# A change to a kernel

A Trainium2 kernel in raw Bass. Each change is traced through the code before it is run; then its result is given, and at the end why.

## The inputs

From the reference program:

~~~python
kernel_name = 'mk_lm_tower_d1_tok_ids1024_r4_8096b7'
~~~

The reference program's inputs, by name, type and shape:

~~~text
x: int32 [32, 128]
L0_tok_emb_W: float32 [256, 64]
L0_tok_emb_b: float32 [256]
L0_tok_Wq: float32 [256, 256]
L0_tok_bq: float32 [256]
L0_tok_Wk: float32 [256, 256]
L0_tok_bk: float32 [256]
L0_tok_Wv: float32 [256, 256]
L0_tok_bv: float32 [256]
L0_tok_Wo: float32 [256, 256]
L0_tok_bo: float32 [256]
L0_attn_Wq: float32 [256, 256]
L0_attn_Wk: float32 [256, 256]
L0_attn_Wv: float32 [256, 256]
L0_attn_Wbeta: float32 [256, 16]
L0_attn_Wg: float32 [256, 256]
L0_attn_Wout: float32 [256, 256]
L0_attn_ln_g: float32 [256]
L0_attn_ln_b: float32 [256]
L0_ffn_gate_w: float32 [32, 256]
L0_ffn_gate_b: float32 [32]
L0_ffn_w1: float32 [32, 257, 1024]
L0_ffn_w2: float32 [32, 1025, 256]
~~~

## The kernel

This version passes the check below. Parts that the changes do not touch are left out, as marked.

~~~python
import concourse.bass as bass
from concourse import mybir
from contextlib import ExitStack
F32 = mybir.dt.float32
I32 = mybir.dt.int32
ALU = mybir.AluOpType
ACT = mybir.ActivationFunctionType
AX = mybir.AxisListType
P = 128
B, T = 32, 128
E, C = 256, 64
H, D = 16, 16
X, HID, TOPK = 32, 1024, 8
KT = E // P
PAIRS = B // 2
HP = H // 2
GB = P // H
GROUPS = B // GB
ROWS = D
RT = ROWS * T
QB = P // X
QUADS = B // QB
NPROJ = 4 * E + H
HT = HID // P
EPS = 1e-5
BIG = 1e30
START = 16
class Chain:
    def __init__(self, eng, sem):
        self.eng, self.sem, self.base, self.k, self.i, self.per, self.first = eng, sem, 0, 0, None, 0, 0
# ... lines 31 to 34 left out
    def link(self, ins):
        self.k += 1
        ins.then_inc(self.sem, 1)
        self.eng.wait_ge(self.sem, self.value())
# ... lines 39 to 43 left out
def tower(nc, a, out):
    with ExitStack() as life:
        sems = {}
        fresh = []
        def sem(name):
            assert name not in sems, name
            sems[name] = life.enter_context(nc.semaphore(name))
            if "chain" not in name:
                fresh.append(sems[name])
            return sems[name]
        def sb(ctx, name, shape, dt=F32, side=None):
            return ctx.enter_context(nc.sbuf_tensor(name, shape, dt, **({"side": side} if side else {})))
        def pb(ctx, name, width):
            return ctx.enter_context(nc.psum_tensor(name, [P, width], F32))
        def start(sp):
            for s in fresh:
                sp.sem_inc(s, START)
            fresh.clear()
        m = {"start": start}
        m["rec_in"] = nc.dram_tensor("rec_in", [4, B, E, T], F32, kind="Internal").ap()
# ... lines 64 to 74 stand in the diff
        with ExitStack() as mid:
            recurrence(nc, m, sem, lambda n, s, d=F32: sb(mid, n, s, d), lambda n, w: pb(mid, n, w))
        for name, shape in (("h2", [P, B, E]), ("picked", [P, QUADS, T]), ("merged", [P, KT, X, B]),
                            ("b1_sb", [X, HID]), ("b2_sb", [X, E])):
            m[name] = sb(life, name, shape)
# ... lines 80 to 91 stand in the diff
        combine(nc, m, sem, out)
def row_statistics(nc, ch, six, mean, var, tmp):
    ch.link(nc.vector.tensor_tensor(mean, six[:, :, 1], six[:, :, 4], ALU.add))
    ch.link(nc.vector.tensor_scalar(mean, mean, 0.5, None, ALU.mult))
    ch.link(nc.vector.tensor_tensor(tmp, six[:, :, 1], mean, ALU.subtract))
    ch.link(nc.vector.tensor_tensor(tmp, tmp, tmp, ALU.mult))
    ch.link(nc.vector.tensor_tensor(var, six[:, :, 2], six[:, :, 5], ALU.add))
    ch.link(nc.vector.scalar_tensor_tensor(var, var, 1.0 / E, tmp, ALU.mult, ALU.add))
def inverse_root(nc, ch, x, y, t):
    ch.link(nc.vector.tensor_scalar(t.bitcast(I32), x.bitcast(I32), 1, None, ALU.logical_shift_right))
    ch.link(nc.vector.tensor_scalar(y.bitcast(I32), t.bitcast(I32), -1.0, float(0x5F3759DF), ALU.mult, ALU.add))
    for _ in range(3):
        ch.link(nc.vector.scalar_tensor_tensor(t, y, -0.5, y, ALU.mult, ALU.mult))
        ch.link(nc.vector.tensor_tensor(t, t, x, ALU.mult))
        ch.link(nc.vector.scalar_tensor_tensor(y, t, 1.5, y, ALU.add, ALU.mult))
def bcast_rows(vec, parts=P):
    return vec.partition_broadcast(parts)
def token_attention(nc, a, m, sem, sb):
    ident, onehot, h_tab = m["ident"], m["onehot"], m["h_tab"]
# ... lines 111 to 116 left out
    tok = sb("tok", [P, PAIRS, T], I32)
# ... lines 118 to 122 left out
    cnt = sb("cnt", [P, PAIRS])
    cnt_diag = sb("cnt_diag", [P, PAIRS, C])
    cnt1 = sb("cnt1", [P, PAIRS, C])
    logc = sb("logc", [P, PAIRS, C])
# ... lines 127 to 133 left out
    score = sb("score", [P, H, C])
    stats6 = sb("stats6", [P, PAIRS, 6])
    m["cnt"], m["stats6"], m["same_half"] = cnt, stats6, same_half
    with ExitStack() as ctx:
# ... lines 138 to 170 left out
        def _(pool):
            pch = Chain(pool, sem("p_chain0"))
            pch.link(nc.gpsimd.memset(ident[:], 0.0))
            pch.link(nc.gpsimd.affine_select(out=ident[:], in_=ident[:], compare_op=ALU.not_equal, fill=1.0,
# ... lines 175 to 178 left out
            pch.link(nc.gpsimd.memset(m["mhalf"][:], -0.5))
# ... lines 180 to 190 left out
            nc.gpsimd.tensor_tensor(ident64[:], ident[:, 0:C], ident[:, C:P], ALU.add).then_inc(masks, 1)
        @block.vector
        def _(dve):
# ... lines 194 to 203 left out
            ch.link(nc.vector.reduce_sum(cnt[:], onehot[:], AX.X))
            nc.vector.tensor_tensor(cnt_diag[:], ident64[:].unsqueeze(1).broadcast_to([P, PAIRS, C]),
                                    cnt[:].unsqueeze(2).broadcast_to([P, PAIRS, C]), ALU.mult).then_inc(c_dg, 1)
            dve.wait_ge(q_mm, START + 1)
            for k in range(KT):
                last = nc.vector.tensor_scalar(q_t[:, k], ps[4][:, k * P:(k + 1) * P], bqk[:, 0, k:k + 1],
                                               float(D) ** -0.5, ALU.add, ALU.mult)
# ... lines 211 to 214 left out
            for k in range(KT):
                last = nc.vector.tensor_tensor(k_heads[:, k], k_t[:, k].unsqueeze(1).broadcast_to([P, GB, C]),
                                               col_head[:].unsqueeze(2).broadcast_to([P, GB, C]), ALU.mult)
# ... lines 218 to 220 left out
            half = row_half[:].unsqueeze(1)
            nc.vector.tensor_tensor(v_pair[:, :, 0:2 * D].rearrange("p g (s d) -> p g s d", d=D),
                                    v_tab[:].rearrange("p (g s d) -> p g s d", s=2, d=D),
                                    half.unsqueeze(3).broadcast_to([P, HP, 2, D]), ALU.mult)
            ch.link(nc.vector.tensor_copy(v_pair[:, :, 2 * D:], half.broadcast_to([P, HP, 2])))
            ch.link(nc.vector.tensor_tensor(base[:], ps[5][:, E:2 * E], bo_b[:], ALU.add))
            dve.wait_ge(c_mm, START + 1)
            for k in range(2):
                sl = slice(k * PAIRS // 2, (k + 1) * PAIRS // 2)
# ... lines 230 to 234 left out
            ch.link(nc.vector.scalar_tensor_tensor(logc[:], cnt_diag[:], BIG, logc[:], ALU.mult, ALU.add))
        @block.tensor
        def _(pe):
            pe.wait_ge(masks, START + 1)
            for n in range(4):
                pe.wait_ge(ld_w, START + 16 * 4)
                for ki in range(KT):
                    for ko in range(KT):
                        last = nc.tensor.transpose(ps[n][:, ki * E + ko * P:ki * E + (ko + 1) * P],
                                                   w_nat[:, n, ko, ki * P:(ki + 1) * P], ident[:])
# ... lines 245 to 259 left out
            for k in range(KT):
                last = nc.tensor.transpose(ps[5][:, E + k * P:E + (k + 1) * P], emb_t[:, k], ident[:])
            last.then_inc(e_tp, 1)
            pe.wait_ge(c_dg, START + 1)
            for k in range(2):
                last = nc.tensor.matmul(ps[6 + k][:], same_half[:],
                                        cnt_diag[:, k * PAIRS // 2:(k + 1) * PAIRS // 2].rearrange("p r c -> p (r c)"),
# ... lines 267 to 273 left out
    with ExitStack() as ctx:
        def sbx(n, s):
            return ctx.enter_context(nc.sbuf_tensor(n, s, F32))
        logit = [sbx(f"logit{i}", [P, H, C]) for i in range(2)]
        prob = [sbx(f"prob{i}", [P, H * C]) for i in range(2)]
        prob_t = [sbx(f"prob_t{i}", [P, HP, P]) for i in range(2)]
        top = [sbx(f"top{i}", [P, H]) for i in range(2)]
# ... lines 281 to 285 left out
        ps_t = [ctx.enter_context(nc.psum_tensor(f"ps_t{i}", [P, HP * P], F32)) for i in range(2)]
# ... lines 287 to 294 left out
        TURNS = PAIRS // 2
# ... lines 296 to 299 left out
        def _(pool):
            with nc.gpsimd.Fori(0, TURNS) as i:
                for s in range(2):
                    pool.wait_ge(ex_ok[s], START + i)
                    nc.gpsimd.tensor_tensor(logit[s][:], score[:],
                                            logc[:, bass.ds(2 * i + s, 1)].broadcast_to([P, H, C]), ALU.add)\
                        .then_inc(sc_ok[s], 1)
        @block.vector
        def _(dve):
# ... lines 309 to 314 left out
            def finish(i, s):
# ... lines 316 to 318 left out
                nc.vector.tensor_tensor(cx[s][:].rearrange("p (g s d) -> p g s d", s=2, d=D),
                                        c[:, :, 0:2 * D].rearrange("p g (s d) -> p g s d", d=D),
                                        rden[s][:].unsqueeze(3).broadcast_to([P, HP, 2, D]),
                                        ALU.mult).then_inc(cx_ok[s], 1)
            def output(i, s, r):
# ... lines 324 to 327 left out
                nc.vector.tensor_copy(h_tab[:, bass.ds(r, 1)], yrow[s][:].unsqueeze(1)).then_inc(y_ok[s], 1)
# ... lines 329 to 344 left out
        def _(act):
# ... lines 346 to 350 left out
            def copy_prob(i, s):
                act.wait_ge(pt_mm[s], START + i + 1)
                act.wait_ge(cx_mm[s], START + i)
                nc.scalar.copy(prob_t[s][:].rearrange("p g c -> p (g c)"), ps_t[s][:]).then_inc(pt_ok[s], 1)
# ... lines 355 to 413 left out
def recurrent_inputs(nc, a, m, sem, sb):
    ident, onehot, h_tab, g_tab, mhalf = m["ident"], m["onehot"], m["h_tab"], m["g_tab"], m["mhalf"]
# ... lines 416 to 428 left out
    with ExitStack() as ctx:
# ... lines 430 to 440 left out
        def _(dve):
# ... lines 442 to 445 left out
            nc.vector.tensor_tensor(wm[:, 0], wn[:], mean_r, ALU.mult).then_inc(w_ok, 1)
# ... lines 447 to 451 left out
            nc.vector.tensor_tensor(wm[:, 1], wn[:], ex2[:], ALU.mult).then_inc(w_ok, 1)
            dve.wait_ge(sum_mm, START + 2)
            nc.vector.tensor_scalar(varb[:], ps[:, 1, 0:PAIRS], EPS, None, ALU.add).then_inc(pow_in, 1)
# ... lines 455 to 460 left out
        def _(pool):
            pool.wait_ge(pow_in, START + 1)
            nc.gpsimd.tensor_tensor(rstd_b[:], varb[:], mhalf[:, 0:PAIRS], ALU.pow).then_inc(pow_ok, 1)
            pool.wait_ge(pow_in, START + 2)
            nc.gpsimd.tensor_tensor(rstd_1[:], var1[:], mhalf[:, 0:PAIRS], ALU.pow).then_inc(pow_ok, 1)
        @block.tensor
        def _(pe):
            for n in range(2):
                pe.wait_ge(w_ok, START + n + 1)
                nc.tensor.matmul(ps[:, n, 0:PAIRS], same_half[:], wm[:, n], start=True, stop=True).then_inc(sum_mm, 1)
    with ExitStack() as ctx:
        def sbx(n, s):
            return ctx.enter_context(nc.sbuf_tensor(n, s, F32))
# ... lines 474 to 495 left out
        TURNS = PAIRS // 2
        @block.vector
        def _(dve):
            ch = Chain(dve, sem("v_chain3"))
            def rows(i, s, r):
# ... lines 501 to 504 left out
                nc.vector.tensor_scalar(x1[s][:].unsqueeze(1), h, mean_1[:, bass.ds(r, 1)], rstd_1[:, bass.ds(r, 1)],
                                        ALU.subtract, ALU.mult).then_inc(x_ok[s], 1)
# ... lines 507 to 540 left out
        def _(pool):
            with nc.gpsimd.Fori(0, TURNS) as i:
                for s in range(2):
                    pool.wait_ge(f_mm[s], START + i)
                    nc.gpsimd.tensor_copy(hot[s][:].unsqueeze(1), onehot[:, bass.ds(2 * i + s, 1)]).then_inc(hot_ok[s], 1)
        @block.scalar
        def _(act):
# ... lines 548 to 577 left out
            with nc.scalar.Fori(2, TURNS) as t:
                step(t)
            step(TURNS, new=False)
            step(TURNS + 1, new=False, old=False)
        @block.tensor
        def _(pe):
            def transpose_rows(i, s):
                pe.wait_ge(x_ok[s], START + i + 1)
                pe.wait_ge(sg_ok[s], START + i)
                for k in range(KT):
                    last = nc.tensor.transpose(ps_x[s][:, k * P:(k + 1) * P], x1[s][:, k * P:(k + 1) * P], ident[:])
                last.then_inc(xt_mm[s], 1)
            def project(i, s):
# ... lines 591 to 593 left out
                for dst, lo, n in ((ps_qk[:], 0, 2 * E), (ps_vg[:], 2 * E, 2 * E), (ps_x[s][:, E:E + H], 4 * E, H)):
                    for k in range(KT):
                        last = nc.tensor.matmul(dst, x1_t[s][:, k], w_all[:, k, lo:lo + n],
                                                start=k == 0, stop=k == KT - 1)
                last.then_inc(pj_mm[s], 1)
            def to_positions(i, s):
# ... lines 600 to 602 left out
                for j in range(4):
                    for k in range(KT):
                        for q in range(2):
                            rows = slice(q * C, (q + 1) * C)
# ... lines 607 to 623 left out
            with nc.tensor.Fori(2, TURNS) as t:
                step(t)
            step(TURNS, new=False)
            step(TURNS + 1, new=False, old=False)
        @block.sync
        def _(sp):
            m["start"](sp)
            dst = rec_in.rearrange("j b (k p) t -> j b p k t", p=P)
            with nc.sync.Fori(0, TURNS) as i:
                for s in range(2):
                    sp.wait_ge(f_ok[s], START + i + 1)
                    for q in range(2):
                        for j in range(4):
                            sp.dma_start(dst[j][bass.ds(4 * i + 2 * s + q, 1)].rearrange("b p k t -> (b p) k t"),
                                         feat[s][:, q, j]).then_inc(f_st[s], 16)
            for s in range(2):
                sp.wait_ge(f_st[s], START + 128 * TURNS)
def recurrence(nc, m, sem, sb, pb):
    ident, rec_in, rec_out = m["ident"], m["rec_in"], m["rec_out"]
# ... lines 643 to 657 left out
    with ExitStack() as ctx:
# ... lines 659 to 663 left out
        src = rec_in.rearrange("j (g b) (h i) t -> g (b h) j (i t)", b=GB, h=H)
        NF = D // 2 + 1
        def part(par, j, lo, hi):
            return inp[:, bass.ds(par, 1), j, lo * T:hi * T].rearrange("p o n -> p (o n)")
        @block.sync
        def _(sp):
# ... lines 670 to 672 left out
            with nc.sync.Fori(1, GROUPS) as g:
# ... lines 674 to 676 left out
                for j in range(4):
                    sp.dma_start(inp[:, bass.ds(g % 2, 1), j], src[bass.ds(g, 1), :, j].rearrange("g p n -> p g n"))\
                        .then_inc(ld_g, 16)
                sp.wait_ge(o_ok, START + g)
                sp.dma_start(rec_out.rearrange("(g b) (h i) t -> g (b h) (i t)", b=GB, h=H)[bass.ds(g - 1, 1)]
                             .rearrange("g p n -> (g p) n"), osb[:]).then_inc(o_st, 16)
            sp.wait_ge(o_ok, START + GROUPS)
            sp.dma_start(rec_out.rearrange("(g b) (h i) t -> g (b h) (i t)", b=GB, h=H)[GROUPS - 1], osb[:])\
# ... lines 685 to 687 left out
        def _(pool):
            with nc.gpsimd.Fori(0, GROUPS) as g:
                pool.wait_ge(ld_g, START + g * 64 + 64)
                for c in range(N):
                    pool.wait_ge(upd_free, START + g * N + c + 1)
                    for lo, hi, off in pieces(shift(c)):
                        last = nc.gpsimd.tensor_tensor(upd[c % 2][:, lo * T:hi * T], part(g % 2, 3, lo, hi),
                                                       part(g % 2, 1, lo + off, hi + off), ALU.mult)
                    last.then_inc(upd_ok, 1)
        @block.scalar
        def _(act):
# ... lines 699 to 703 left out
            def factors(g, which):
                for f in which:
# ... lines 706 to 708 left out
                    nc.scalar.activation(ps_a[:, 0:rows * T].rearrange("p (i t) -> p i t", t=T)[:, :, 1:],
                                         prod[:, 0:rows * T].rearrange("p (i t) -> p i t", t=T)[:, :, 1:],
                                         ACT.Copy, bias=1.0, scale=-1.0).then_inc(fac_ok, 1)
            factors(0, range(NF))
            with nc.scalar.Fori(1, GROUPS) as g:
# ... lines 714 to 718 left out
        def _(dve):
            ch = Chain(dve, sem("v_chain4"))
            ch.link(nc.vector.memset(ps_a[:].rearrange("p (i t) -> p i t", t=T)[:, :, 0], 0.0))
            dve.sem_inc(upd_free, 2)
            dve.sem_inc(a_zero, 1)
            def products(g, f):
# ... lines 725 to 727 left out
                for lo, hi, off in pieces(f):
                    if lo < rows:
                        last = nc.vector.tensor_tensor(prod[:, lo * T:hi * T], part(g % 2, 2, lo, hi),
                                                       part(g % 2, 1, lo + off, hi + off), ALU.mult)
                last.then_inc(prod_ok, 1)
            with nc.vector.Fori(0, GROUPS) as g:
                dve.wait_ge(ld_g, START + g * 64 + 64)
                products(g, 0)
                for c, (d, mirrored) in enumerate(chunks):
# ... lines 737 to 749 left out
                    for lo, hi, f0 in runs:
                        ins = nc.vector.tensor_tensor_scan(state[:, lo * T:hi * T],
                                                           ps_a[:, f0 * T:(f0 + hi - lo) * T],
                                                           upd[c % 2][:, lo * T:hi * T], 0.0, ALU.mult, ALU.add)
# ... lines 754 to 756 left out
                    for lo, hi, off in pieces(shift(c)):
                        ins = nc.vector.tensor_tensor(read[c % 2][:, lo * T:hi * T], state[:, lo * T:hi * T],
                                                      part(g % 2, 0, lo + off, hi + off), ALU.mult)
                    ins.then_inc(read_ok, 1)
        @block.tensor
        def _(pe):
            pe.sem_inc(read_free, 2)
            with nc.tensor.Fori(0, GROUPS) as g:
                pe.wait_ge(o_ok, START + g)
                for c in range(N):
                    pe.wait_ge(read_ok, START + g * N + c + 1)
                    for n in range(4):
                        last = nc.tensor.matmul(ps_o[:, n * 512:(n + 1) * 512], ident[:],
# ... lines 770 to 772 left out
def recurrent_outputs(nc, a, m, sem, sb, replace_tables):
    ident, onehot, h_tab, g_tab, mhalf = m["ident"], m["onehot"], m["h_tab"], m["g_tab"], m["mhalf"]
    h2, picked, merged, rec_out = m["h2"], m["picked"], m["merged"], m["rec_out"]
    w_out = sb("w_out", [P, KT, E])
    lng, lnb = sb("lng", [P, E]), sb("lnb", [P, E])
# ... lines 778 to 786 stand in the diff
    idle = sb("idle", [P, TOPK])
# ... lines 788 to 794 stand in the diff
    lg = sb("lg_q", [P, T])
    nmx = sb("nmx", [P, 1])
    den = sb("den", [P, 1])
    rden = sb("rden_q", [P, 1])
    pr = sb("pr", [P, T])
    top8 = sb("top8", [P, TOPK])
    rep = sb("rep", [P, T])
    mask = sb("mask", [P, T])
    pm = sb("pm", [P, T])
    pm_t = sb("pm_t", [P, P])
    with ExitStack() as ctx:
        ps_a = ctx.enter_context(nc.psum_tensor("pq_a", [P, QB, E], F32))
        ps_g = ctx.enter_context(nc.psum_tensor("pq_g", [P, QB, E], F32))
        ps_z = ctx.enter_context(nc.psum_tensor("pq_z", [P, QB, E], F32))
        ps_h = ctx.enter_context(nc.psum_tensor("pq_h", [P, QB, E], F32))
        names = ("o_ld", "o_w", "o_gwt", "o_gwt_ok", "o_hot", "o_at", "o_gt", "o_zn", "o_z", "o_zt",
                 "o_ztok", "o_h", "o_hc", "o_x", "o_xt", "o_xtok", "o_lg", "o_nm", "o_ex", "o_pm", "o_pt", "o_ptok",
# ... lines 812 to 818 stand in the diff
        pch, ch = Chain(nc.gpsimd, sem("p_chain1")), Chain(nc.vector, sem("v_chain5"))
# ... lines 820 to 826 stand in the diff
                sp.wait_ge(o_at, START + i)
                for j in range(QB):
                    sp.dma_start(ao[:, j], src[:, bass.ds(QB * i + j, 1)].rearrange("p b k t -> p (b k) t"))\
                        .then_inc(o_ld, 16)
        def scalar_head(act):
            act.dma_start(w_out[:], a["L0_attn_Wout"].rearrange("(k p) o -> p k o", p=P)).then_inc(o_w, 16)
            act.dma_start(lng[:], bcast_rows(a["L0_attn_ln_g"])).then_inc(o_w, 16)
            act.dma_start(lnb[:], bcast_rows(a["L0_attn_ln_b"])).then_inc(o_w, 16)
            act.dma_start(gw[:], a["L0_ffn_gate_w"]).then_inc(o_w, 16)
# ... lines 836 to 843 stand in the diff
        def scalar_program(act, tail):
            def copy_x2(i):
                act.wait_ge(o_xt, START + i + 1)
                nc.scalar.copy(x2_t[:].rearrange("p j k c -> p (j k c)"), ps_z[:].rearrange("p j e -> p (j e)"))\
                    .then_inc(o_xtok, 1)
# ... lines 849 to 852 left out
            def copy_picks(i):
                act.wait_ge(o_pt, START + i + 1)
                nc.scalar.copy(pm_t[:], ps_g[:, 1, 0:P]).then_inc(o_ptok, 1)
            def copy_merged(i):
                act.wait_ge(o_mm, START + i + 1)
                for k in range(KT):
                    ins = nc.scalar.copy(merged[:, k, :, bass.ds(QB * i, QB)],
                                         ps_g[:, 2, k * P:(k + 1) * P].rearrange("p (j x) -> p x j", j=QB))
                ins.then_inc(o_mc, 1)
            def copy_z(i):
                act.wait_ge(o_zt, START + i + 1)
                nc.scalar.copy(z_t[:].rearrange("p j k c -> p (j k c)"), ps_z[:].rearrange("p j e -> p (j e)"))\
                    .then_inc(o_ztok, 1)
            def copy_h2(i):
                act.wait_ge(o_h, START + i + 1)
                nc.scalar.copy(h2[:, bass.ds(QB * i, QB)], ps_h[:]).then_inc(o_hc, 1)
            def entries(i):
                act.wait_ge(o_h, START + i)
                for s in range(2):
                    rows = slice(s * C, (s + 1) * C)
                    nc.scalar.copy(hot[rows, s::2], onehot[rows, bass.ds(2 * i, 2)])
                nc.scalar.copy(gq[:], g_tab[:, bass.ds(2 * i, 2)]).then_inc(o_hot, 1)
                nc.scalar.copy(hq[:], h_tab[:, bass.ds(2 * i, 2)]).then_inc(o_hot, 1)
# ... lines 876 to 897 left out
            with nc.scalar.Fori(2, QUADS) as t:
                step(t)
        def gpsimd_program(pool, tail):
            def root(n, i):
                pool.wait_ge(o_bn[n], START + i + 1)
                nc.gpsimd.tensor_tensor(rs[:, n], ve[:, n], mhalf[:, 0:QB], ALU.pow).then_inc(o_pow[n], 1)
            def scale(i):
                pool.wait_ge(o_zn, START + i + 1)
                pch.link(nc.gpsimd.tensor_tensor(z[:], z[:], lng[:].unsqueeze(1).broadcast_to([P, QB, E]), ALU.mult))
                nc.gpsimd.tensor_tensor(z[:], z[:], lnb[:].unsqueeze(1).broadcast_to([P, QB, E]), ALU.add)\
                    .then_inc(o_zs, 1)
            def keep_picks(i):
                pool.wait_ge(o_pm, START + i + 1)
                nc.gpsimd.tensor_copy(picked[:, bass.ds(i, 1)], pm[:].unsqueeze(1)).then_inc(o_pmc, 1)
# ... lines 912 to 926 left out
            with nc.gpsimd.Fori(2, QUADS) as t:
# ... lines 928 to 930 left out
        def vector_program(dve, tail):
# ... lines 932 to 934 left out
                ch.link(last)
                row_statistics(nc, ch, bn[:], mean[:, n], ve[:, n], tmp[:])
                nc.vector.tensor_scalar(ve[:, n], ve[:, n], EPS, None, ALU.add).then_inc(o_bn[n], 1)
            def normalise(i):
# ... lines 939 to 945 stand in the diff
                last.then_inc(o_zn, 1)
# ... lines 947 to 954 stand in the diff
                dve.wait_ge(o_pow[1], START + i + 1)
                dve.wait_ge(o_mm, START + i)
                for j in range(QB):
                    last = nc.vector.tensor_scalar(x2[:, j], ps_h[:, j], mean[:, 1, j:j + 1], rs[:, 1, j:j + 1],
                                                   ALU.subtract, ALU.mult)
                last.then_inc(o_x, 1)
            def pick(i):
                dve.wait_ge(o_lg, START + i + 1)
                ch.link(nc.vector.tensor_scalar(lg[:], ps_g[:, 0, 0:T], gb[:, 0:1], None, ALU.add))
                nc.vector.tensor_reduce(nmx[:], lg[:], AX.X, ALU.max, negate=True).then_inc(o_nm, 1)
                dve.wait_ge(o_ex, START + i + 1)
                ch.link(nc.vector.reciprocal(rden[:], den[:]))
                ch.link(nc.vector.tensor_scalar(pr[:], pr[:], rden[:, 0:1], None, ALU.mult))
# ... lines 968 to 974 left out
                nc.vector.tensor_tensor(pm[:], pr[:], mask[:], ALU.mult).then_inc(o_pm, 1)
# ... lines 976 to 991 left out
            with nc.vector.Fori(2, QUADS) as t:
# ... lines 993 to 995 left out
        def tensor_head(pe):
            pe.wait_ge(o_w, START + 16 * 8)
            for k in range(KT):
                last = nc.tensor.transpose(ps_z[:, 0, k * X:(k + 1) * X], gw[:, k * P:(k + 1) * P], ident[0:X, 0:X])
            last.then_inc(o_gwt, 1)
            pe.wait_ge(o_gwt_ok, START + 1)
        def tensor_program(pe, tail):
            def transpose_in(i):
                pe.wait_ge(o_ld, START + 64 * i + 64)
                pe.wait_ge(o_zn, START + i)
                for j in range(QB):
                    for k in range(KT):
                        last = nc.tensor.transpose(ps_a[:, j, k * P:(k + 1) * P], ao[:, j, k], ident[:])
                last.then_inc(o_at, 1)
            def gates(i, older):
                pe.wait_ge(o_hot, START + 2 * i + 1)
                pe.wait_ge(o_z, START + i)
                pe.wait_ge(o_mc, START + older)
                for j in range(QB):
                    last = nc.tensor.matmul(ps_g[:, j], hot[:, j], gq[:, j // 2], start=True, stop=True)
                last.then_inc(o_gt, 1)
            def transpose_z(i, older):
                pe.wait_ge(o_z, START + i + 1)
# ... lines 1019 to 1025 stand in the diff
                pe.wait_ge(o_hot, START + 2 * i + 2)
                pe.wait_ge(o_x, START + i)
                for j in range(QB):
                    nc.tensor.matmul(ps_h[:, j], hot[:, j], hq[:, j // 2], start=True, stop=False)
                    for k in range(KT):
                        last = nc.tensor.matmul(ps_h[:, j], z_t[:, j, k], w_out[:, k], start=False, stop=k == KT - 1)
                last.then_inc(o_h, 1)
            def transpose_x2(i):
                pe.wait_ge(o_x, START + i + 1)
                pe.wait_ge(o_ztok, START + i + 1)
                for j in range(QB):
                    for k in range(KT):
                        last = nc.tensor.transpose(ps_z[:, j, k * P:(k + 1) * P], x2[:, j, k * P:(k + 1) * P], ident[:])
                last.then_inc(o_xt, 1)
            def logits(i):
                pe.wait_ge(o_xtok, START + i + 1)
                for j in range(QB):
                    for k in range(KT):
                        last = nc.tensor.matmul(ps_g[j * X:(j + 1) * X, 0, 0:T], gw_t[:, k], x2_t[:, j, k],
                                                start=k == 0, stop=k == KT - 1)
                last.then_inc(o_lg, 1)
            def merge(i):
                pe.wait_ge(o_pm, START + i + 1)
                nc.tensor.transpose(ps_g[:, 1, 0:P], pm[:], ident[:]).then_inc(o_pt, 1)
                pe.wait_ge(o_ptok, START + i + 1)
                for j in range(QB):
                    for k in range(KT):
                        last = nc.tensor.matmul(ps_g[:, 2, k * P + j * X:k * P + (j + 1) * X],
                                                x2[:, j].rearrange("t (p k) -> t k p", k=KT)[:, k],
                                                pm_t[:, j * X:(j + 1) * X], start=True, stop=True)
# ... lines 1056 to 1078 left out
            with nc.tensor.Fori(2, QUADS) as t:
# ... lines 1080 to 1094 left out
                def _(dve):
                    vector_program(dve, tail)
                @block.tensor
                def _(pe):
                    tensor_program(pe, tail)
# ... lines 1100 to 1116 stand in the diff
    with ExitStack() as ctx:
        ps_1 = [ctx.enter_context(nc.psum_tensor(f"ps_1{s}", [P, HID], F32)) for s in range(2)]
# ... lines 1119 to 1146 stand in the diff
                    sp.dma_start(exp_out[:, bass.ds(QB * q + j, 1)].rearrange("b x e -> b (x e)"),
# ... lines 1148 to 1157 stand in the diff
            sp.wait_ge(eo_st, START + 16 * QB * TURNS * 2)
        @block.vector
# ... lines 1160 to 1203 stand in the diff
        def sbx(n, s):
            return ctx.enter_context(nc.sbuf_tensor(n, s, F32))
        oq = sbx("oq", [P, QUADS, E])
        res = [sbx(f"res{s}", [P, QB, E]) for s in range(2)]
        ps_o = [ctx.enter_context(nc.psum_tensor(f"ps_fo{j}", [P, 512], F32)) for j in range(QB)]
# ... lines 1209 to 1215 left out
        TURNS = QUADS // 2
        @block.sync
        def _(sp):
            m["start"](sp)
            src = exp_out.rearrange("(q j) x e -> (j x) q e", j=QB)
            for h in range(2):
                quads = slice(h * QUADS // 2, (h + 1) * QUADS // 2)
# ... lines 1223 to 1225 left out
        def _(pe):
            for q in range(QUADS):
# ... lines 1228 to 1231 left out
                for j in range(QB):
                    rows = slice(j * X, (j + 1) * X)
# ... lines 1234 to 1236 left out
        def _(dve):
            with nc.vector.Fori(0, TURNS) as i:
                for s in range(2):
                    dve.wait_ge(f_mm[s], START + i + 1)
                    dve.wait_ge(f_out[s], START + 16 * i)
                    for j in range(QB):
                        last = nc.vector.tensor_tensor(res[s][:, bass.ds(j, 1)], psx[s][j][:, 0:E].unsqueeze(1),
                                                       h2[:, bass.ds(2 * QB * i + QB * s + j, 1)], ALU.add)
                    last.then_inc(f_add[s], 1)
        @block.scalar
        def _(act):
            dst = out.rearrange("(q j) t e -> q t j e", j=QB)
            with nc.scalar.Fori(0, TURNS) as i:
                for s in range(2):
                    act.wait_ge(f_add[s], START + i + 1)
                    act.dma_start(dst[bass.ds(2 * i + s, 1)].rearrange("q t j e -> (q t) j e"), res[s][:])\
                        .then_inc(f_out[s], 16)
            for s in range(2):
                act.wait_ge(f_out[s], START + 16 * TURNS)
_INS = ["x", "L0_tok_emb_W", "L0_tok_emb_b", "L0_tok_Wq", "L0_tok_bq", "L0_tok_Wk", "L0_tok_bk", "L0_tok_Wv",
        "L0_tok_bv", "L0_tok_Wo", "L0_tok_bo", "L0_attn_Wq", "L0_attn_Wk", "L0_attn_Wv", "L0_attn_Wbeta",
        "L0_attn_Wg", "L0_attn_Wout", "L0_attn_ln_g", "L0_attn_ln_b", "L0_ffn_gate_w", "L0_ffn_gate_b",
        "L0_ffn_w1", "L0_ffn_w2"]
def kernel(**inputs):
# ... lines 1261 to 1270 left out
    out = nc.dram_tensor("out_dram", (B, T, E), _mybir.dt.float32, kind="ExternalOutput").ap()
# ... lines 1272 to 1274 left out
~~~

## The check

Each version is built for the chip and then run in the instruction-level simulator with its race detector on. The run must end, and the outputs must be finite and agree with the reference within bounds. A version can fail by a data race, a semaphore race, a deadlock, NaN or inf, wrong values, a read of memory that it has not written, or a refusal by the build. The simulator fills memory that was never written with NaN and refuses most reads of bytes that still belong to an earlier tile.

## Change 1, to the kernel above

~~~diff
--- before.py
+++ after.py
@@ -64,11 +64,11 @@
         m["rec_out"] = nc.dram_tensor("rec_out", [B, E, T], F32, kind="Internal").ap()
         m["exp_out"] = nc.dram_tensor("exp_out", [B, X, E], F32, kind="Internal").ap()
         m["ident"] = sb(life, "ident", [P, P])
+        m["mhalf"] = sb(life, "mhalf", [P, PAIRS])
         tables = life.enter_context(ExitStack())
         m["h_tab"] = sb(tables, "h_tab", [P, PAIRS, E], side="right")
         m["g_tab"] = sb(tables, "g_tab", [P, PAIRS, E], side="right")
         m["onehot"] = sb(tables, "onehot", [P, PAIRS, T], side="right")
-        m["mhalf"] = sb(tables, "mhalf", [P, 2 * H], side="right")
         with ExitStack() as front:
             token_attention(nc, a, m, sem, lambda n, s, d=F32: sb(front, n, s, d))
             recurrent_inputs(nc, a, m, sem, lambda n, s, d=F32: sb(front, n, s, d))
@@ -80,12 +80,14 @@
         weights = life.enter_context(ExitStack())
         m["w1_sb"] = [sb(weights, "w1_sb0", [P, QB, KT, HID])]
         m["w2_sb"] = [sb(weights, "w2_sb0", [P, QB, HT, E])]
+        m["ao"] = sb(tables, "ao", [P, QB, KT, T], side="right")
+        m["gq"] = sb(tables, "gq", [P, 2, E], side="right")
         with ExitStack() as mid:
             def replace_tables():
                 tables.close()
                 m["w1_sb"].append(sb(weights, "w1_sb1", [P, QB, KT, HID], side="right"))
+                m["w2_sb"].append(sb(weights, "w2_sb1", [P, QB, HT, E], side="right"))
             recurrent_outputs(nc, a, m, sem, lambda n, s, d=F32: sb(mid, n, s, d), replace_tables)
-        m["w2_sb"].append(sb(weights, "w2_sb1", [P, QB, HT, E]))
         with ExitStack() as last:
             experts(nc, a, m, sem, lambda n, s, d=F32: sb(last, n, s, d))
         weights.close()
@@ -778,9 +780,9 @@
     gw = sb("gw", [X, E])
     gw_t = sb("gw_t", [P, KT, X])
     gb = sb("gb", [P, 1])
-    ao = sb("ao", [P, QB, KT, T])
     hot = sb("hot_q", [P, QB, T])
-    hq, gq = sb("hq", [P, 2, E]), sb("gq", [P, 2, E])
+    hq = sb("hq", [P, 2, E])
+    ao, gq = m["ao"], m["gq"]
     bn = sb("bn_q", [P, QB, 6])
     mean = sb("mean_q", [P, 2, QB])
     tmp = sb("tmp_q", [P, QB])
@@ -788,7 +790,6 @@
     ve = sb("ve_q", [P, 2, QB])
     rs = sb("rs_q", [P, 2, QB])
     z = sb("z_q", [P, QB, E])
-    zg = sb("zg_q", [P, QB, E])
     z_t = sb("z_t", [P, QB, KT, P])
     x2 = sb("x2", [P, QB, E])
     x2_t = sb("x2_t", [P, QB, KT, P])
@@ -812,7 +813,7 @@
                  "o_mm", "o_mc", "o_pmc", "o_zs")
         (o_ld, o_w, o_gwt, o_gwt_ok, o_hot, o_at, o_gt, o_zn, o_z, o_zt, o_ztok, o_h, o_hc, o_x, o_xt,
          o_xtok, o_lg, o_nm, o_ex, o_pm, o_pt, o_ptok, o_mm, o_mc, o_pmc, o_zs) = (sem(n) for n in names)
-        w1_ld, w2_ld = ([sem(f"{n}{s}") for s in range(2)] for n in ("w1_ld", "w2_ld"))
+        w1_ld, w2_ld = ([[sem(f"{n}{s}{h}") for h in range(2)] for s in range(2)] for n in ("w1_ld", "w2_ld"))
         wbias, hot_zero = sem("wbias"), sem("hot_zero")
         o_bn, o_pow = ([sem(f"{n}{k}") for k in range(2)] for n in ("o_bn", "o_pow"))
         m["w1_ld"], m["w2_ld"], m["wbias"] = w1_ld, w2_ld, wbias
@@ -820,7 +821,10 @@
         def sync_program(sp, tail):
             m["start"](sp)
             if tail:
-                load_w1(sp, a, m, QB, m["w1_sb"][1], w1_ld[1])
+                for h in range(2):
+                    load_w1(sp, a, QB, h, m["w1_sb"][1], w1_ld[1])
+                for h in range(2):
+                    load_w2(sp, a, QB, h, m["w2_sb"][1], w2_ld[1])
                 return
             src = rec_out.rearrange("b (k p) t -> p b k t", p=P)
             with nc.sync.Fori(0, QUADS) as i:
@@ -836,8 +840,10 @@
             for j in range(QB):
                 act.dma_start(gb[j * X:(j + 1) * X], a["L0_ffn_gate_b"].unsqueeze(1)).then_inc(o_w, 16)
             load_bias(act, a, m, wbias)
-            load_w1(act, a, m, 0, m["w1_sb"][0], w1_ld[0])
-            load_w2(act, a, m, 0, m["w2_sb"][0], w2_ld[0])
+            for h in range(2):
+                load_w1(act, a, 0, h, m["w1_sb"][0], w1_ld[0])
+            for h in range(2):
+                load_w2(act, a, 0, h, m["w2_sb"][0], w2_ld[0])
             act.wait_ge(o_gwt, START + 1)
             nc.scalar.copy(gw_t[:], ps_z[:, 0, 0:KT * X].rearrange("p (k x) -> p k x", k=KT)).then_inc(o_gwt_ok, 1)
             act.wait_ge(hot_zero, START + 1)
@@ -939,7 +945,7 @@
                 dve.wait_ge(o_at, START + i + 1)
                 statistics(ps_a, 0)
                 dve.wait_ge(o_pow[0], START + i + 1)
-                dve.wait_ge(o_z, START + i)
+                dve.wait_ge(o_zt, START + i)
                 for j in range(QB):
                     last = nc.vector.tensor_scalar(z[:, j], ps_a[:, j], mean[:, 0, j:j + 1], rs[:, 0, j:j + 1],
                                                    ALU.subtract, ALU.mult)
@@ -947,8 +953,7 @@
             def gate(i):
                 dve.wait_ge(o_gt, START + i + 1)
                 dve.wait_ge(o_zs, START + i + 1)
-                dve.wait_ge(o_zt, START + i)
-                nc.vector.tensor_tensor(zg[:], z[:], ps_g[:], ALU.mult).then_inc(o_z, 1)
+                nc.vector.tensor_tensor(z[:], z[:], ps_g[:], ALU.mult).then_inc(o_z, 1)
             def normalise_h2(i):
                 dve.wait_ge(o_hc, START + i + 1)
                 statistics(ps_h, 1)
@@ -1019,7 +1024,7 @@
                 pe.wait_ge(o_xtok, START + older)
                 for j in range(QB):
                     for k in range(KT):
-                        last = nc.tensor.transpose(ps_z[:, j, k * P:(k + 1) * P], zg[:, j, k * P:(k + 1) * P], ident[:])
+                        last = nc.tensor.transpose(ps_z[:, j, k * P:(k + 1) * P], z[:, j, k * P:(k + 1) * P], ident[:])
                 last.then_inc(o_zt, 1)
             def residual_and_project(i):
                 pe.wait_ge(o_ztok, START + i + 1)
@@ -1100,17 +1105,19 @@
 def load_bias(eng, a, m, done):
     eng.dma_start(m["b1_sb"][:], a["L0_ffn_w1"][:, E]).then_inc(done, 16)
     eng.dma_start(m["b2_sb"][:], a["L0_ffn_w2"][:, HID]).then_inc(done, 16)
-def load_w1(eng, a, m, x, dst, done):
-    eng.dma_start(dst[:].rearrange("p x k n -> p x (k n)"),
-                  a["L0_ffn_w1"][bass.ds(x, QB), 0:E].rearrange("x (p k) n -> p x (k n)", k=KT)).then_inc(done, 16)
-def load_w2(eng, a, m, x, dst, done):
-    eng.dma_start(dst[:].rearrange("p x k n -> p x (k n)"),
-                  a["L0_ffn_w2"][bass.ds(x, QB), 0:HID].rearrange("x (p k) n -> p x (k n)", k=HT)).then_inc(done, 16)
+def load_w1(eng, a, x, h, dst, done):
+    eng.dma_start(dst[:, :, h],
+                  a["L0_ffn_w1"][bass.ds(x, QB), 0:E].rearrange("x (p k) n -> k p x n", k=KT)[h]).then_inc(done[h], 16)
+def load_w2(eng, a, x, h, dst, done):
+    half = slice(h * HT // 2, (h + 1) * HT // 2)
+    eng.dma_start(dst[:, :, half].rearrange("p x n e -> p x (n e)"),
+                  a["L0_ffn_w2"][bass.ds(x, QB), 0:HID].rearrange("x (p h n) e -> h p x (n e)", h=2, n=HT // 2)[h])\
+        .then_inc(done[h], 16)
 def experts(nc, a, m, sem, sb):
     ident, merged, exp_out = m["ident"], m["merged"], m["exp_out"]
     w1, w2, b1, b2, w1_ld, w2_ld = m["w1_sb"], m["w2_sb"], m["b1_sb"], m["b2_sb"], m["w1_ld"], m["w2_ld"]
     mq = sb("mq", [P, KT, QB, B])
-    sel = sb("sel", [X, QB, B])
+    sel1, sel2 = sb("sel1", [X, QB, B]), sb("sel2", [X, QB, B])
     hg = sb("hg", [P, HID])
     h_t = sb("h_t", [P, HT, P])
     eo = sb("eo", [P, X // QB, E])
@@ -1119,28 +1126,32 @@
         ps_t = ctx.enter_context(nc.psum_tensor("ps_ht", [P, HT, P], F32))
         ps_2 = [ctx.enter_context(nc.psum_tensor(f"ps_2{s}", [P, 512], F32)) for s in range(2)]
         block = ctx.enter_context(nc.Block())
-        mq_ok, gl, ht, htok, eo_ok, eo_st = (sem(n) for n in ("mq_ok", "gl", "ht", "htok", "eo_ok", "eo_st"))
+        mq_ok, sel_ok, gl, ht, htok, eo_ok, eo_st = (
+            sem(n) for n in ("mq_ok", "sel_ok", "gl", "ht", "htok", "eo_ok", "eo_st"))
         l1, l2 = ([sem(f"{n}{s}") for s in range(2)] for n in ("l1_", "l2_"))
         TURNS = X // QB // 2
         @block.gpsimd
         def _(pool):
             with nc.gpsimd.Fori(0, TURNS) as i:
                 for s in range(2):
-                    pool.wait_ge(l2[1 - s], START + i + s)
-                    nc.gpsimd.tensor_copy(mq[:], merged[:, :, bass.ds(QB * (2 * i + s), QB)])
-                    nc.gpsimd.tensor_copy(sel[:], ident[0:X, bass.ds(QB * (2 * i + s), QB)].unsqueeze(2)
+                    q = 2 * i + s
+                    pool.wait_ge(l1[1 - s], START + 2 * i + 2 * s)
+                    nc.gpsimd.tensor_copy(mq[:], merged[:, :, bass.ds(QB * q, QB)])
+                    nc.gpsimd.tensor_copy(sel1[:], ident[0:X, bass.ds(QB * q, QB)].unsqueeze(2)
                                           .broadcast_to([X, QB, B])).then_inc(mq_ok, 1)
+                    pool.wait_ge(mq_ok, START + q + 1)
+                    pool.wait_ge(l2[1 - s], START + 2 * i + 2 * s)
+                    nc.gpsimd.tensor_copy(sel2[:], sel1[:]).then_inc(sel_ok, 1)
         @block.scalar
         def _(act):
             with nc.scalar.Fori(0, TURNS) as i:
                 for s in range(2):
-                    act.wait_ge(l1[s], START + i + 1)
-                    act.wait_ge(ht, START + 2 * i + s)
+                    act.wait_ge(l1[s], START + 2 * i + 2)
+                    act.wait_ge(ht, START + 4 * i + 2 * s)
                     nc.scalar.activation(hg[:], ps_1[s][:], ACT.Gelu).then_inc(gl, 1)
         @block.sync
         def _(sp):
             m["start"](sp)
-            load_w2(sp, a, m, QB, w2[1], w2_ld[1])
             def store(q):
                 sp.wait_ge(eo_ok, START + q + 1)
                 for j in range(QB):
@@ -1148,10 +1159,12 @@
                                  eo[j * B:(j + 1) * B, bass.ds(q, 1)].rearrange("b i e -> b (i e)")).then_inc(eo_st, 16)
             with nc.sync.Fori(1, TURNS) as i:
                 for s in range(2):
-                    sp.wait_ge(l1[s], START + i)
-                    load_w1(sp, a, m, QB * (2 * i + s), w1[s], w1_ld[s])
-                    sp.wait_ge(l2[s], START + i)
-                    load_w2(sp, a, m, QB * (2 * i + s), w2[s], w2_ld[s])
+                    for h in range(2):
+                        sp.wait_ge(l1[s], START + 2 * i - 1 + h)
+                        load_w1(sp, a, QB * (2 * i + s), h, w1[s], w1_ld[s])
+                    for h in range(2):
+                        sp.wait_ge(l2[s], START + 2 * i - 1 + h)
+                        load_w2(sp, a, QB * (2 * i + s), h, w2[s], w2_ld[s])
                     store(2 * (i - 1) + s)
             for s in range(2):
                 store(2 * (TURNS - 1) + s)
@@ -1160,44 +1173,58 @@
         def _(dve):
             with nc.vector.Fori(0, TURNS) as i:
                 for s in range(2):
-                    dve.wait_ge(ht, START + 2 * i + s + 1)
-                    dve.wait_ge(l2[1 - s], START + i + s)
-                    nc.vector.tensor_copy(h_t[:], ps_t[:]).then_inc(htok, 1)
-                    dve.wait_ge(l2[s], START + i + 1)
+                    dve.wait_ge(l2[1 - s], START + 2 * i + 2 * s)
+                    for h in range(2):
+                        dve.wait_ge(ht, START + 4 * i + 2 * s + h + 1)
+                        half = slice(h * HT // 2, (h + 1) * HT // 2)
+                        nc.vector.tensor_copy(h_t[:, half], ps_t[:, half]).then_inc(htok, 1)
+                    dve.wait_ge(l2[s], START + 2 * i + 2)
                     nc.vector.tensor_copy(eo[:, bass.ds(2 * i + s, 1)], ps_2[s][:, 0:E].unsqueeze(1)).then_inc(eo_ok, 1)
         @block.tensor
         def _(pe):
-            pe.wait_ge(m["wbias"], START + 32)
-            ones = sel[:].rearrange("x j b -> x (j b)")
-            with nc.tensor.Fori(0, TURNS) as i:
-                for s in range(2):
-                    pe.wait_ge(mq_ok, START + 2 * i + s + 1)
-                    pe.wait_ge(w1_ld[s], START + 16 * i + 16)
+            def first_layer(i, s):
+                pe.wait_ge(mq_ok, START + 2 * i + s + 1)
+                pe.wait_ge(gl, START + 2 * i + s - 1)
+                for n in range(2):
+                    cols = slice(n * 512, (n + 1) * 512)
+                    nc.tensor.matmul(ps_1[s][:, cols], sel1[:].rearrange("x j b -> x (j b)"), b1[:, cols],
+                                     start=True, stop=False, skip_group_check=True)
+                for k in range(KT):
+                    pe.wait_ge(w1_ld[s][k], START + 16 * i + 16)
                     for n in range(2):
                         cols = slice(n * 512, (n + 1) * 512)
-                        nc.tensor.matmul(ps_1[s][:, cols], ones, b1[:, cols], start=True, stop=False,
-                                         skip_group_check=True)
-                        for k in range(KT):
-                            for j in range(QB):
-                                last = nc.tensor.matmul(ps_1[s][j * B:(j + 1) * B, cols], mq[:, k, j],
-                                                        w1[s][:, j, k, cols], start=False, stop=k == KT - 1,
-                                                        skip_group_check=True)
+                        for j in range(QB):
+                            last = nc.tensor.matmul(ps_1[s][j * B:(j + 1) * B, cols], mq[:, k, j],
+                                                    w1[s][:, j, k, cols], start=False, stop=k == KT - 1,
+                                                    skip_group_check=True)
                     last.then_inc(l1[s], 1)
-                    pe.wait_ge(gl, START + 2 * i + s + 1)
-                    pe.wait_ge(htok, START + 2 * i + s)
-                    for n in range(HT):
+            def transpose_hidden(i, s):
+                pe.wait_ge(gl, START + 2 * i + s + 1)
+                pe.wait_ge(htok, START + 4 * i + 2 * s)
+                for h in range(2):
+                    for n in range(h * HT // 2, (h + 1) * HT // 2):
                         last = nc.tensor.transpose(ps_t[:, n], hg[:].rearrange("q (p n) -> q n p", n=HT)[:, n], ident[:])
                     last.then_inc(ht, 1)
-                    pe.wait_ge(htok, START + 2 * i + s + 1)
-                    pe.wait_ge(w2_ld[s], START + 16 * i + 16)
-                    pe.wait_ge(eo_ok, START + 2 * i + s)
-                    nc.tensor.matmul(ps_2[s][:, 0:E], ones, b2[:], start=True, stop=False, skip_group_check=True)
-                    for n in range(HT):
-                        for j in range(QB):
-                            last = nc.tensor.matmul(ps_2[s][j * B:(j + 1) * B, 0:E], h_t[:, n, j * B:(j + 1) * B],
-                                                    w2[s][:, j, n], start=False, stop=n == HT - 1,
-                                                    skip_group_check=True)
-                    last.then_inc(l2[s], 1)
+            def second_layer(i, s):
+                pe.wait_ge(sel_ok, START + 2 * i + s + 1)
+                pe.wait_ge(eo_ok, START + 2 * i + s)
+                nc.tensor.matmul(ps_2[s][:, 0:E], sel2[:].rearrange("x j b -> x (j b)"), b2[:],
+                                 start=True, stop=False, skip_group_check=True)
+                for n in range(HT):
+                    if n % (HT // 2) == 0:
+                        pe.wait_ge(w2_ld[s][n // (HT // 2)], START + 16 * i + 16)
+                        pe.wait_ge(htok, START + 4 * i + 2 * s + n // (HT // 2) + 1)
+                    for j in range(QB):
+                        last = nc.tensor.matmul(ps_2[s][j * B:(j + 1) * B, 0:E], h_t[:, n, j * B:(j + 1) * B],
+                                                w2[s][:, j, n], start=False, stop=n == HT - 1, skip_group_check=True)
+                    if n % (HT // 2) == HT // 2 - 1:
+                        last.then_inc(l2[s], 1)
+            pe.wait_ge(m["wbias"], START + 32)
+            with nc.tensor.Fori(0, TURNS) as i:
+                for s in range(2):
+                    first_layer(i, s)
+                    transpose_hidden(i, s)
+                    second_layer(i, s)
 def combine(nc, m, sem, out):
     h2, picked, exp_out = m["h2"], m["picked"], m["exp_out"]
     with ExitStack() as ctx:
~~~

### Trace

1. The hunks in order.
 - Tower: `mhalf` moves to the left side under `life`, with shape `[P, PAIRS]`.
 - Tower: `ao` and `gq` join `tables` on the right. `w2_sb1` is allocated on the right inside `replace_tables`.
 - `recurrent_outputs`: `zg` goes. `w1_ld`/`w2_ld` become 2x2 semaphores, and the loads split into halves, with both `w2_sb1` halves issued in the tail.
 - `normalise` waits on `o_zt`, `gate` writes `z` in place and `transpose_z` reads `z`.
 - `load_w1`/`load_w2` take `h`.
 - `experts`: `sel` becomes `sel1`/`sel2`, `sel_ok` is new, `l1`, `l2`, `ht` and `htok` count two per quad, and the PE body splits into three functions.

2. `mhalf` has 16 columns now. The printed readers take `mhalf[:, 0:PAIRS]` and `mhalf[:, 0:QB]`, so 16 columns suffice. The writer is `memset(m["mhalf"][:], -0.5)`. Being on the left, it survives `tables.close()` for any tail `root`.

3. Does the tail fit with 64 KiB on the right while `mid` is open? In bytes per partition:
 - Life and weights: ident 512, mhalf 64, h2 32768, picked 4096, merged 8192, b1 4096, b2 1024, w1_sb0 32768, w2_sb0 32768. Sum 116288.
 - Mid: w_out 2048, lng, lnb and gw 3072, gw_t 256, gb 4, hot 2048, hq 2048, the small bn, mean, tmp, idle, ve and rs 240, z, z_t, x2 and x2_t 16384, six 512 B tiles 3072, nmx, den and rden 12, top8 32. Sum 29216.
 - Adding 65536 gives 211040. The Trainium skill gives about 208 KiB usable. The margin is about 1,800 B, enough for 32-byte rounding of five tiny tiles.
 - The main block holds 145504 + 47104 = 192608 and fits. The total closes, though narrowly.

4. Does the tail still read `ao` or `gq` after their bytes become `w2_sb1`? `ao` is loaded by SP over all `QUADS` in the non-tail block, and the tail's SP returns after the weights. `transpose_in` is the reader of `ao`, `gates` of `gq`. `entries(i)` fills `gq` and also reads `onehot`, `h_tab` and `g_tab`, which were already closed before the tail. `hq`, read by the later stage `residual_and_project`, stays in `mid`. The calls that place `gates` and `transpose_in` in steps are left out. The printed lines show no tail read of either.

5. In-place `z`. For quad i, `normalise` waits `o_zt >= START + i`, so transpose_z(i-1) has finished reading. `scale` waits `o_zn` i+1, `gate` waits `o_zs` i+1 and multiplies, and `transpose_z` waits `o_z` i+1. Every writer and reader is in one chain. Dropping `o_z >= START+i` costs nothing, since transpose_z(i-1) itself waited for that count. Dropping `o_zt` from `gate` costs nothing, since `normalise(i)` precedes it through `o_zs`. The `gate` operands are SBUF and one PSUM input, legal on VectorE.

6. Can the earlier `o_zt` wait form a cycle? transpose_z(i-1) needs gate(i-1), which already preceded normalise(i) by the old `o_z` wait. On PE, gates(i) needs entries(i), which needs `o_h` i, hence residual(i-1), hence transpose_z(i-1); so transpose_z(i-1) sits before gates(i). On PE, transpose_in(i+1) needs normalise(i) through `o_zn`, and a cycle through that wait would need it queued ahead of transpose_z(i-1). The order of `step` is left out; nothing printed puts it there.

7. The split loads. `w1` was indexed by row p*2+k; the new `"x (p k) n -> k p x n"[h]` selects k = h, the same bytes. `w2` row p*8+k becomes p*8+h*4+n, and the half slice is 0:4 or 4:8, again the same. Shapes are [128,4,1024] on both sides. The list `m["w2_sb"]` gains entry 1 in `replace_tables`, before the tail must name it. All printed callers use the new argument list.

8. Experts, weight reuse. `last.then_inc(l1[s], 1)` is inside the k loop: two per turn. SP at i=1 waits `l1[s]` START+1 for h=0 and START+2 for h=1; at i=3 START+5 and START+6, matching the releases of turn 2. `l2` increments at n=3 and n=7, with the same counts. PE waits `w1_ld[s][k]` START+16i+16: one DMA per turn on its own semaphore, the next issued only after the release. Partial completions of two DMAs cannot mix.

9. Pool. At q=0, `l1[1] >= START`; at q=1, `l1[0] >= START+2`; at q=7 (i=3, s=1), `l1[0] >= START+8`. Each means first_layer(q-1) is done, freeing `mq` and `sel1`. Does `sel2` read `sel1` stale? `pool.wait_ge(mq_ok, START + q + 1)` stands between. Is `sel2` free? `l2[1-s] >= START+2i+2s` covers second_layer(q-1). The next `sel1` write follows the `sel2` read on the same Q7 cores and partitions; the Trainium skill's GPSIMD page states strict FIFO per core for such work, so that overwrite is ordered.

10. Scalar and hidden activations. `gl >= START+q-1` at q=0 is 15, met after the start increment; at q=2 it is START+1, so ACT has read `ps_1[0]`. ACT waits `l1[s]` START+2i+2 and `ht` START+2q, freeing `hg`. DVE waits `l2[1-s]` before overwriting `h_t`, then `ht` 2q+1 and 2q+2. PE reads half h after `htok` 2q+h+1.

11. Does the half copy collide with PE on `ps_t`? Half 0 is 4*128*4 = 2048 B, one whole bank; half 1 is the next. `ps_1` takes four banks, `ps_t` two, `ps_2` two: eight in all, aligned. The next quad waits `htok` 2q before writing.

12. Accumulation. The bias matmul has `start=True` over each 512-column bank and all 128 partitions; every later one has `start=False`, with k outermost now. The PSUM page's clearing rule is met once per bank. `ps_2[s]` is the same, with `eo_ok >= START+q` before it.

13. Deadlock in experts. PE needs `sel_ok` q+1, which needs `l1` and `l2` of q-1 and `mq_ok` of q: all earlier. DVE's `eo` copy of q-1 precedes its `h_t` copy of q, and PE asks only for `eo_ok` q. No loop.

14. No fault is found. The riskiest access is the tail DMA into `w2_sb1` over the former `ao`/`gq` bytes, with the space margin beside it. The DMAs follow `tables.close()` and target bytes whose printed uses belong to the earlier stages, and the sum of 211040 B closes the space. The forecast is a pass, with the remaining doubt on the omitted step order.

Verdict before the run: it passes the check (chance of passing: 82 in 100).

### Result

The version failed with a data race.

~~~text
RaceCondition: Single-core race (core 0)
WRITE(sel1) without proper synchronization with prior op READ(sel1) which is Pool instruction #223, but this WRITE is only synchronized with Pool instructions through #222.
Prior Instruction I-3380 :  PL TensorCopy wait:S[l2_1]>=R[Pool_tmp_3359] out=[dt.float32@sel2_set:[[128, 32], [1, 128]]] in=[dt.float32@sel1_set:[[128, 32], [1, 128]]]  update:S[sel_ok]++1
Current Instruction I-3395 :  PL TensorCopy out=[dt.float32@sel1_set:[[128, 32], [1, 128]]] in=[dt.float32@ident_set:R[Pool_tmp_3398][[128, 32], [1, 4], [0, 32]]]  update:S[mq_ok]++1
~~~

## Trying a fix

Both lines of the message are Pool copies in `experts`. The prior one, I-3380 (Pool #223), reads `sel1` into `sel2`; its wait on `l2_1` places it at s=0. The current one, I-3395, writes `sel1` for the following quad, ordered only through #222. At s=1 that quad waits for `l1[0] >= START + 2 * i + 2`, which proves that PE has used `sel1`, not that Pool's copy has ended. The `mq_ok` wait covers the earlier `sel1` write only. The change added the copy to `sel2`; step 9 took queue order as enough. A repair can supply a wait for the preceding copy's `sel_ok` before each new `sel1` write: START + q, since q copies precede quad q. Directly before that write, `mq` stays unaffected, and the s=1 to s=0 wrap is covered too.

~~~diff
--- before.py
+++ after.py
@@ -1138,4 +1138,5 @@
                     pool.wait_ge(l1[1 - s], START + 2 * i + 2 * s)
                     nc.gpsimd.tensor_copy(mq[:], merged[:, :, bass.ds(QB * q, QB)])
+                    pool.wait_ge(sel_ok, START + q)
                     nc.gpsimd.tensor_copy(sel1[:], ident[0:X, bass.ds(QB * q, QB)].unsqueeze(2)
                                           .broadcast_to([X, QB, B])).then_inc(mq_ok, 1)
~~~

At quad q the wait counts q finished `sel2` copies, so the preceding read of `sel1` is complete; at q=0 the start increment alone satisfies it. The preceding copy needs only `l2` from quad q-2, so no cycle arises, and the next `sel_ok` increment follows this wait in Pool order. No space is added. `mq`, `hg`, `h_t` and the weight halves recount as guarded; a later hidden fault is the remaining doubt. Chance of passing: 91 in 100.

The patched version passed the check.

The run confirms that ordering the `sel1` write after the `sel2` copy clears the race, with no further fault (not run on a chip). It adds the order that the race detector asks for and keeps what the change set out to do; on a chip it likely adds no protection, as told below. "only `l2` from quad q-2" is short: that copy also waits for its own `mq_ok`. "covers the earlier `sel1` write only" leaves out the `mq` copy before it. No other place needs mending.

## Why change 1 failed

The deciding rule comes from the message: in the simulator, Pool's program order does not order a write after a Pool read. Before the change Pool never read `sel`, and its wait on `l2[1 - s]` covered PE's last reader.

On a chip (not run) only the checker likely objects: both copies span the same 32 partitions, so, with equal start partitions, the same cores read and then write. The GPSIMD page's warning concerns different cores.

The trace in hindsight. Step 9 found the exact pair and closed it wrongly, with "so that overwrite is ordered". It assumed that FIFO on a core satisfies the race detector. It also named the wrong page: "per-Q7 strict FIFO" stands on the TensorE page. The GPSIMD page says that a core starts the next instruction once it has finished its share of the one before, and that completion does not "hold back the next Pool instruction".

The printed code had the evidence. `Chain.link` raises a semaphore and waits on it after Pool instructions. The change itself waits for `mq_ok` between two Pool copies, and step 9 relied on that wait for the read after the write. The same test for the write after the read finds `sel_ok` awaited only in `second_layer`. The patched version adds the missing wait on Pool.

Step 14 then named the tail DMA as riskiest and left this pair out. The byte total in step 3, 211040, and the counts in steps 8 and 10 recount correctly.

To carry over. When a change adds a Pool instruction that reads a buffer which Pool later rewrites, trace the waits before the rewrite back to an increment that follows the completion of that read. FIFO on a Q7 core may serve the chip, but it did not satisfy this race detector.
